# A change to a kernel

A Trainium2 kernel in raw Bass. Each change is traced through the code before it is run; then its result is given, and at the end why.

## The inputs

The reference program's inputs, by name, type and shape:

~~~text
L0_attn_x: float32 [4, 512, 128]
L0_attn_Wq: float32 [128, 128]
L0_attn_bq: float32 [128]
L0_attn_Wk: float32 [128, 128]
L0_attn_bk: float32 [128]
L0_attn_Wv: float32 [128, 128]
L0_attn_bv: float32 [128]
L0_attn_Wl: float32 [128, 128]
L0_attn_bl: float32 [128]
L0_attn_Wo: float32 [128, 128]
L0_attn_bo: float32 [128]
L0_ffn_W_r: float32 [128, 128]
L0_ffn_W_k: float32 [128, 128]
L0_ffn_W_v: float32 [128, 128]
L0_ffn_mu_r: float32 [128]
L0_ffn_mu_k: float32 [128]
~~~

## The kernel

This version passes the check below. Parts that the changes do not touch are left out, as marked.

~~~python
import concourse.bass as bass
from concourse import mybir
from contextlib import ExitStack
def sandwich_kernel(nc, x, Wq, bq, Wk, bk, Wv, bv, Wl, bl, Wo, bo, W_r, W_k, W_v, mu_r, mu_k, out):
    fp32 = mybir.dt.float32
    bf16 = mybir.dt.bfloat16
    u32 = mybir.dt.uint32
    ALU = mybir.AluOpType
    ACT = mybir.ActivationFunctionType
    AX = mybir.AxisListType
    ds = bass.ds
    NB, T, E = x.shape
    H = 16
    D = E // H
    P = 128
    NT = T // P
    GH = 4
    NG = H // GH
    BLK = NG * NT
    LEAD = 6
    PARTS = 3
    ROWS = PARTS * PARTS * D
    KMAX = 96
    KEXP = KMAX + PARTS
    QUAD = 32
    SCALE = float(D) ** -0.5
    EPS = 1e-5
    MINUS_ONES = 0xBF80BF80
    ctx = ExitStack()
    with ctx:
        def sb(name, shape, dt=fp32):
            return ctx.enter_context(nc.sbuf_tensor(name, shape, dt))
        def pb(name, shape, dt=fp32):
            return ctx.enter_context(nc.psum_tensor(name, shape, dt))
        def sem(name):
            return ctx.enter_context(nc.semaphore(name))
        q_scr = nc.dram_tensor("q_scr", [NB, PARTS, D, H, T], bf16, kind="Internal").ap()
        k_scr = nc.dram_tensor("k_scr", [NB, PARTS, D, H, T], bf16, kind="Internal").ap()
        ident = sb("ident", [P, P])
        ident_b = sb("ident_b", [P, P], bf16)
        w_in = sb("w_in", [P, 9, E])
        WQ, WK, WV, WL, WO, WR, WKF, WVF = range(8)
        w_T = sb("w_T", [P, 5, E])
        T_WK, T_WV, T_WR, T_WKF, T_WVF = range(5)
        w_kl = sb("w_kl", [P, 2, E])
        vec = sb("vec", [P, 8])
        V_BQ, V_BK, V_BV, V_BL, V_MR, V_MK = range(6)
# ... lines 48 to 54 left out
        one = sb("one", [P, 1])
# ... lines 56 to 67 left out
        qr = sb("qr", [P, T])
        qp = sb("qp", [P, 2, PARTS, T], bf16)
        kf = sb("kf", [P, T])
        kr = sb("kr", [P, T])
        kp = sb("kp", [P, 2, PARTS, T], bf16)
        v_st = sb("v_st", [P, NB, NT * H * D])
        QS = [sb(f"QS{g}", [P, GH, T], bf16) for g in range(NG)]
        KS = [sb(f"KS{g}", [P, GH, T], bf16) for g in range(NG)]
# ... lines 76 to 78 left out
        MC = GH * NT
        mm = sb("mm", [P, P], bf16)
        mmT = sb("mmT", [PARTS * MC, P], bf16)
        pT = sb("pT", [P, 2, GH, T])
        o_sb = sb("o_sb", [P, T])
# ... lines 84 to 119 left out
        w_mix = sb("w_mix", [P, 5, E])
        w_cen = sb("w_cen", [P, 2, E])
        st_w = sb("st_w", [P, 2, 6])
        mv_w = sb("mv_w", [P, 2, 2])
        psA = pb("psA", [P, 2, 2, T])
        psB = pb("psB", [P, 2, T])
        psO = pb("psO", [P, T])
        psM = pb("psM", [P, T])
        psM_b = psM[:, :].bitcast(bf16)
        s_vec = sem("s_vec")
        s_w = [sem(f"s_w{i}") for i in range(8)]
        s_xin = [sem(f"s_xin{b}") for b in range(NB)]
        s_const = sem("s_const")
        s_ident = sem("s_ident")
        s_warm = sem("s_warm")
        s_padp = sem("s_padp")
        s_padv = sem("s_padv")
        s_wt = sem("s_wt")
        s_wtc = sem("s_wtc")
        s_wkl = sem("s_wkl")
        s_wklc = sem("s_wklc")
        s_bkl = sem("s_bkl")
        s_bklc = sem("s_bklc")
        s_wide = sem("s_wide")
        s_bo = sem("s_bo")
        s_boc = sem("s_boc")
        x_st = sem("x_st")
        x_ve = sem("x_ve")
        x_rs = sem("x_rs")
        x_h = sem("x_h")
        xT_rdy = sem("xT_rdy")
        xT_tak = sem("xT_tak")
        q_rdy = sem("q_rdy")
        q_tak = sem("q_tak")
        q_r1 = sem("q_r1")
        q_p1 = sem("q_p1")
        q_p2 = sem("q_p2")
        k_rdy = sem("k_rdy")
        k_tak = sem("k_tak")
        k_r1 = sem("k_r1")
        k_p1 = sem("k_p1")
        k_p2 = sem("k_p2")
        v_rdy = sem("v_rdy")
        v_tak = sem("v_tak")
        q_wr = [sem(f"q_wr{b}") for b in range(NB)]
        k_wr = [sem(f"k_wr{b}") for b in range(NB)]
        ld = [sem(f"ld{g}") for g in range(NG)]
        LW = PARTS + 1
        vg_rdy = sem("vg_rdy")
        a_rdy = sem("a_rdy")
        a_max = sem("a_max")
        m_p0 = sem("m_p0")
        m_r1 = sem("m_r1")
        m_p1 = sem("m_p1")
        m_p2 = sem("m_p2")
        m_rdy = sem("m_rdy")
        m_tak = sem("m_tak")
        m_in = sem("m_in")
        b_rdy = sem("b_rdy")
        e_rdy = sem("e_rdy")
        pv_done = sem("pv_done")
        o_tak = sem("o_tak")
        on_rdy = sem("on_rdy")
# ... lines 183 to 223 left out
        HALF = NT // 2
# ... lines 225 to 257 left out
        z_wr = sem("z_wr")
        z_bank = {"on": (psA[:, 0, 0, :], psA[:, 0, 1, :]), "oT": (psA[:, 1, 0, :], psA[:, 1, 1, :]),
                  "y": (psB[:, 0, :], psB[:, 1, :]), "x1T": (psM[:, :], psO[:, :])}
        z_bank.update({"r": z_bank["on"], "kf": z_bank["oT"], "f": z_bank["y"]})
        def z_cols(u):
            return slice(HALF * P * u, HALF * P * (u + 1))
        def z_tiles(u):
            return range(HALF * u, HALF * (u + 1))
        JOBS = [("F", "on-1", on_tak, NG, 0), ("M", "m1", m_tak, NG, 2), ("F", "oT", oT_tak, 1, 0),
# ... lines 267 to 270 left out
        PE_AT = {"on-1": (2, 1), "m1": (2, 4), "oT": (3, 0), "y": (3, 3), "on0": (5, 1), "m2": (6, 2),
                 "x1T": (8, 4), "on1": (9, 1), "m3": (10, 3), "r": (10, 4), "kf": (11, 3),
                 "f": (13, 0), "m4": (14, 3), "on2": (15, 0)}
        ACT_AT = {"o-1": (1, 1), "m1": (3, 0), "oT": (3, 1), "o0": (5, 0), "m2": (7, 0), "x1T": (9, 0),
                  "o1": (9, 0), "m3": (10, 1), "r": (11, 0), "kf": (12, 0), "o2": (13, 0),
                  "m4": (15, 0)}
        DVE_AT = {"on-1": (2, 0), "y": (3, 1), "y_stats0": (3, 1), "y_stats1": (3, 1), "on0": (5, 1),
# ... lines 278 to 281 left out
        def job_before(b, job, first, last):
            have = [j for j in JOBS if not (first and j[0] == "F") and not (last and j[0] == "L")]
            at = [j[1] for j in have].index(job)
            if not at:
                return (m_tak, 1) if first else (on_tak, b * NG - 1)
            _, _, taken, a, c = have[at - 1]
            return taken, b * a + c
        def later(n):
            return not isinstance(n, int) or n > 0
        TAIL = BLK - LEAD
        def score_bank(n, i, last):
            if last and n >= TAIL and i >= 2:
                return psA[:, 0, i - 2, :]
            return psB[:, i % 2, :]
        block = ctx.enter_context(nc.Block())
        @block.sync
        def _(sp):
            def load_x(b):
                sp.dma_start(x_all[:, b, :].rearrange("p (t c) -> p t c", t=NT),
                             x[b, :, :].rearrange("(t p) c -> p t c", p=P)).then_inc(s_xin[b], 16)
            load_x(0)
            for i, w in ((WQ, Wq), (WK, Wk), (WV, Wv), (WL, Wl)):
                sp.dma_start(w_in[:, i, :], w[:, :]).then_inc(s_w[i], 16)
            for i, v in ((V_BQ, bq), (V_BK, bk), (V_BV, bv), (V_BL, bl), (V_MR, mu_r), (V_MK, mu_k)):
                sp.dma_start(vec[:, i:i + 1], v.rearrange("(p a) -> p a", a=1)).then_inc(s_vec, 16)
            sp.dma_start(bo_row[:, :], bo.rearrange("(a n) -> a n", a=1)).then_inc(s_vec, 16)
            def write_part(b, i, scr, parts, made, written):
                sp.wait_ge(made, 2 * b + 2 if i == 0 else b + 1)
                sp.dma_start(scr[b, i, :, :, :].rearrange("d h n -> h d n"),
                             parts[:, b % 2, i, :]).then_inc(written[b], 16)
            def write_q(b, i):
                write_part(b, i, q_scr, qp, (q_tak, q_p1, q_p2)[i], q_wr)
            def write_k(b, i):
                write_part(b, i, k_scr, kp, (k_tak, k_p1, k_p2)[i], k_wr)
            def write_parts(b):
                for i in range(PARTS):
                    write_q(b, i)
                    write_k(b, i)
            def load_q(b, g):
                q_src = q_scr[ds(b, 1), :, :, GH * g:GH * (g + 1), :]
                for i in range(PARTS):
                    r = PARTS * D * i
                    sp.dma_start(QS[g][r:r + PARTS * D, :, :].rearrange("p h n -> p (h n)"),
                                 q_src[:, i:i + 1, :, :, :].rearrange("a i d h n -> a (i d) (h n)")
                                 .broadcast_to([PARTS, D, GH * T])).then_inc(ld[g], 16)
            def load_k(b, g):
                k_src = k_scr[ds(b, 1), :, :, GH * g:GH * (g + 1), :]
                sp.dma_start(KS[g][0:ROWS, :, :].rearrange("p h n -> p (h n)"),
                             k_src.rearrange("a i d h n -> a (i d) (h n)")
                             .broadcast_to([PARTS, PARTS * D, GH * T])).then_inc(ld[g], 16)
            def put_maxima(n, g):
                sp.wait_ge(m_tak, n + 1)
                sp.dma_start(QS[g][KMAX:KEXP, :, :].rearrange("p h n -> p (h n)"),
                             mmT[:, :]).then_inc(m_in, 16)
            def store(b):
                sp.wait_ge(out_rdy, b + 1)
                sp.dma_start(out[ds(b, 1), :, :].rearrange("a (t p) c -> (a p) t c", p=P),
                             out_sb[:, :, :]).then_inc(out_wr, 16)
            for b in range(1, NB):
                load_x(b)
            write_q(0, 0)
            write_k(0, 0)
            write_q(0, 1)
            write_q(0, 2)
            write_k(0, 1)
            write_k(0, 2)
            sp.wait_ge(q_wr[0], 16 * PARTS)
            for g in range(NG):
                sp.wait_ge(s_padp, (1, 4, 7, 10)[g])
                if g == 0:
                    sp.wait_ge(s_padv, 2)
                load_q(0, g)
                if g == 0:
                    sp.wait_ge(k_wr[0], 16 * PARTS)
                load_k(0, g)
            write_parts(1)
            put_maxima(0, 0)
            for b in range(2, NB):
                write_parts(b)
            for b in range(1, NB):
                sp.wait_ge(q_wr[b], 16 * PARTS)
                sp.wait_ge(k_wr[b], 16 * PARTS)
            def batch(b, first, last):
                for g in range(NG):
                    if g < NG - 1 or not last:
                        put_maxima(b * NG + (g + 1), (g + 1) % NG)
                    if not last:
                        sp.wait_ge(b_rdy, b * (BLK * GH) + GH * NT * (g + 1))
                        load_q(b + 1, g)
                        load_k(b + 1, g)
                if not first:
                    store(b - 1)
            batch(0, True, False)
            with sp.Fori(1, NB - 1) as i:
                batch(i, False, False)
            batch(NB - 1, False, True)
            for u in range(2):
                sp.wait_ge(z_out, u + 1)
                sp.dma_start(out[NB - 1, z_cols(u), :].rearrange("(t p) c -> p t c", p=P),
                             out_sb[:, HALF * u:HALF * (u + 1), :]).then_inc(z_wr, 16)
            sp.wait_ge(out_wr, 16 * (NB - 1))
            sp.wait_ge(z_wr, 16 * 2)
        @block.gpsimd
        def _(pool):
            steps = [0]
            def link(ins):
                steps[0] += 1
                ins.then_inc(s_const, 1)
                pool.wait_ge(s_const, steps[0])
# ... lines 391 to 393 left out
            nc.gpsimd.tensor_copy(ident_b[:, :], ident[:, :]).then_inc(s_ident, 1)
            for dst, value in ((neghalf, -0.5), (eps, EPS), (one, 1.0), (minus, -1.0)):
                last = nc.gpsimd.memset(dst[:, :], value)
            link(last)
            def copy(dst, src, free):
                return nc.gpsimd.tensor_tensor(dst, src, one[:, :].broadcast_to([P, free]), ALU.mult)
            def rstd_x(b):
                pool.wait_ge(x_st, (b + 1) * (2 * NT))
                nc.gpsimd.tensor_tensor(ve_x[:, b, :], mv_x[:, b, :, 1], eps[:, :],
                                        ALU.add).then_inc(x_ve, 1)
                pool.wait_ge(x_ve, b + 1)
                nc.gpsimd.tensor_tensor(rs_x[:, b, :], ve_x[:, b, :], neghalf[:, :],
                                        ALU.pow).then_inc(x_rs, 1)
            def scale_and_shift(b, stats, mv, ve, rs, nm, nb, v_sem, r_sem, m_sem, b_sem):
                pool.wait_ge(stats, (b + 1) * (2 * NT))
                nc.gpsimd.tensor_tensor(ve[:, :], mv[:, :, 1], eps[:, :], ALU.add).then_inc(v_sem, 1)
                nc.gpsimd.tensor_tensor(nm[:, :], mv[:, :, 0], minus[:, :], ALU.mult).then_inc(m_sem, 1)
                pool.wait_ge(v_sem, b + 1)
                nc.gpsimd.tensor_tensor(rs[:, :], ve[:, :], neghalf[:, :], ALU.pow).then_inc(r_sem, 1)
                pool.wait_ge(m_sem, b + 1)
                pool.wait_ge(r_sem, b + 1)
                nc.gpsimd.tensor_tensor(nb[:, :], nm[:, :], rs[:, :], ALU.mult).then_inc(b_sem, 1)
            def split_qk(b):
                for full, rest, parts, taken, r1, p2 in ((qf, qr, qp, q_tak, q_r1, q_p2),
                                                         (kf, kr, kp, k_tak, k_r1, k_p2)):
                    pool.wait_ge(taken, b * 2 + 2)
                    pool.wait_ge(p2, b)
                    nc.gpsimd.tensor_tensor(rest[:, :], full[:, :], parts[:, b % 2, 0, :],
                                            ALU.subtract).then_inc(r1, 1)
                for rest, parts, p1, p2 in ((qr, qp, q_p1, q_p2), (kr, kp, k_p1, k_p2)):
                    pool.wait_ge(p1, b + 1)
                    nc.gpsimd.tensor_tensor(parts[:, b % 2, 2, :], rest[:, :], parts[:, b % 2, 1, :],
                                            ALU.subtract).then_inc(p2, 1)
            def v_group(b, g, first):
                if not first:
                    pool.wait_ge(pv_done, b * BLK + (NT * (g + 1) - BLK))
                v = v_st[:, ds(b, 1), :].rearrange("p a (t h d) -> p (a t) h d", t=NT, h=H)
                nc.gpsimd.tensor_tensor(Vg[:, g, :, :, 0:D], v[:, :, GH * g:GH * (g + 1), :],
                                        one[:, :].unsqueeze(2).unsqueeze(3).broadcast_to([P, NT, GH, D]),
                                        ALU.mult).then_inc(vg_rdy, 1)
            pads = [0]
            def pad(ap, value):
                pads[0] += 1
                nc.gpsimd.memset(ap.rearrange("p h n -> p (h n)").bitcast(u32), value)\
                    .then_inc(s_padp, 1)
                pool.wait_ge(s_padp, pads[0])
            def split_maxima(n, g):
                pool.wait_ge(a_max, (n + 1) * (2 * NT))
                if later(n):
                    pool.wait_ge(m_rdy, n)
                m, r = mx[:, g % 2, :], mr[:, g % 2, :]
                copy(mm[:, 0:MC], m, MC).then_inc(m_p0, 1)
                pool.wait_ge(m_p0, n + 1)
                nc.gpsimd.tensor_tensor(r, m, mm[:, 0:MC], ALU.subtract).then_inc(m_r1, 1)
                pool.wait_ge(m_r1, n + 1)
                copy(mm[:, MC:2 * MC], r, MC).then_inc(m_p1, 1)
                pool.wait_ge(m_p1, n + 1)
                nc.gpsimd.tensor_tensor(mm[:, 2 * MC:3 * MC], r, mm[:, MC:2 * MC],
                                        ALU.subtract).then_inc(m_p2, 1)
            pad(QS[0][64:KMAX, :, :], 0)
            rstd_x(0)
            link(nc.gpsimd.memset(mm[:, :], 0.0))
            link(nc.gpsimd.memset(ones_row[:, :], 1.0))
            for g in range(1, NG):
                pad(QS[g][64:KMAX, :, :], 0)
                pad(KS[g][64:KMAX, :, :], 0)
                pad(KS[g][KMAX:KEXP, :, :], MINUS_ONES)
                if g == 2:
                    rstd_x(1)
                    pool.wait_ge(x_rs, 2)
            link(nc.gpsimd.memset(Vg[:, :, :, :, :].rearrange("p g t h c -> p (g t h c)"), 0.0))
            link(nc.gpsimd.memset(Vg[:, :, :, :, D:D + 1], 1.0))
            link(nc.gpsimd.memset(xs[:, 0:1], 0.0))
            for b in range(2, NB):
                rstd_x(b)
            split_qk(1)
            pool.wait_ge(v_tak, 1)
            for g in range(NG):
                v_group(0, g, True)
            split_qk(2)
            split_maxima(0, 0)
            split_qk(3)
            def batch(b, first, last):
                if not first:
                    v_group(b, NG - 1, False)
# ... lines 479 to 501 left out
                if not first:
                    finish(b - 1)
            def normalise_rows(e, src, dst, rs, nb, shifts, done, before):
                pool.wait_ge(shifts, e + 1)
                if before is not None and later(e):
                    pool.wait_ge(before, e)
                nc.gpsimd.tensor_tensor(idle_p[:, :], one[:, :], one[:, :], ALU.mult)
                for t in range(NT):
                    last = nc.gpsimd.tensor_scalar(dst[:, t, :], src[:, t, :], rs[:, t:t + 1],
                                                   nb[:, t:t + 1], ALU.mult, ALU.add)
                last.then_inc(done, 1)
            def add_x(e):
                pool.wait_ge(y_z, e + 1)
                nc.gpsimd.tensor_tensor(x1[:, :, :].rearrange("p t c -> p (t c)"),
                                        x_all[:, ds(e, 1), :].rearrange("p a n -> p (a n)"),
                                        zy[:, :, :].rearrange("p t c -> p (t c)"),
                                        ALU.add).then_inc(x1_rdy, 1)
            def subtract_previous(e):
                pool.wait_ge(x1T_tak, e + 1)
                nc.gpsimd.tensor_tensor(dx[:, :], xs[:, 1:1 + T], xs[:, 0:T],
                                        ALU.subtract).then_inc(d_rdy, 1)
            def add_one(e):
                pool.wait_ge(r_tak, e + 1)
                nc.gpsimd.tensor_tensor(rr[:, :], er[:, :], one[:, :].broadcast_to([P, NT * E]),
                                        ALU.add).then_inc(r_add, 1)
            def square(e):
                pool.wait_ge(kf_tak, e + 1)
                nc.gpsimd.tensor_tensor(kact[:, :], krelu[:, :], krelu[:, :],
                                        ALU.mult).then_inc(ka_rdy, 1)
            def finish(e):
                scale_and_shift(e, f_st, mv_f, ve_f, rs_f, nm_f, nb_f, f_ve, f_rs, f_nm, f_nb)
                normalise_rows(e, f_sb, zf, rs_f, nb_f, f_nb, f_z, out_rdy)
                pool.wait_ge(f_z, e + 1)
                if later(e):
                    pool.wait_ge(out_wr, e * 16)
                nc.gpsimd.tensor_tensor(out_sb[:, :, :], x1[:, :, :], zf[:, :, :],
                                        ALU.add).then_inc(out_rdy, 1)
# ... lines 539 to 542 left out
            def z_rstd(u, stats, mv, ve, rs, v_sem, r_sem):
                h = slice(HALF * u, HALF * (u + 1))
                pool.wait_ge(stats, 2 * HALF * (u + 1))
                nc.gpsimd.tensor_tensor(ve[:, h], mv[:, h, 1], eps[:, h], ALU.add).then_inc(v_sem, 1)
                pool.wait_ge(v_sem, u + 1)
                nc.gpsimd.tensor_tensor(rs[:, h], ve[:, h], neghalf[:, h], ALU.pow).then_inc(r_sem, 1)
# ... lines 549 to 559 left out
        def _(act):
# ... lines 561 to 563 left out
            nc.scalar.copy(w_T[:, 0:4, :].rearrange("p a n -> p (a n)"), psA[:, 0, 0, :])\
                .then_inc(s_wtc, 1)
            nc.scalar.copy(w_T[:, 4, :], psA[:, 0, 1, 0:E]).then_inc(s_wtc, 1)
            def take_xT(b):
                act.wait_ge(xT_rdy, b + 1)
                if b >= 2:
                    act.wait_ge(v_rdy, b - 1)
                nc.scalar.copy(xhT[:, b % 2, :], psB[:, 0, :]).then_inc(xT_tak, 1)
            def take_parts(b, ps, full, parts, bias, ready, r1, taken, written):
                act.wait_ge(ready, b + 1)
                if b >= 1:
                    act.wait_ge(r1, b)
                if b >= 2:
                    act.wait_ge(written[b - 2], 16 * PARTS)
                nc.scalar.activation(full[:, :], ps[:, :], ACT.Identity, bias=bias).then_inc(taken, 1)
                nc.scalar.activation(parts[:, b % 2, 0, :], ps[:, :], ACT.Identity,
                                     bias=bias).then_inc(taken, 1)
            def take_q(b):
                take_parts(b, psO, qf, qp, vec[:, V_BQ:V_BQ + 1], q_rdy, q_r1, q_tak, q_wr)
            def take_k(b):
                take_parts(b, psM, kf, kp, b_kl[:, 0:1], k_rdy, k_r1, k_tak, k_wr)
            def second_part(b, rest, parts, r1, p1):
                act.wait_ge(r1, b + 1)
                nc.scalar.copy(parts[:, b % 2, 1, :], rest[:, :]).then_inc(p1, 1)
            def take_v(b):
                act.wait_ge(v_rdy, b + 1)
                nc.scalar.copy(v_st[:, b, :], psB[:, 1, :]).then_inc(v_tak, 1)
# ... lines 591 to 599 left out
            def take_maxima(n, bank=psM_b):
                act.wait_ge(m_rdy, n + 1)
                if later(n):
                    act.wait_ge(m_in, n * 16)
                nc.scalar.copy(mmT[:, :], bank[0:PARTS * MC, 0:P]).then_inc(m_tak, 1)
            act.wait_ge(s_bo, 1)
            for t in range(NT):
                last = nc.scalar.copy(bout[:, t, :], psA[:, 1, 1, 0:E])
            last.then_inc(s_boc, 1)
            def take_first_maxima(_):
                take_maxima(0, psB[:, 0, :].bitcast(bf16))
            def second_q(b):
                second_part(b, qr, qp, q_r1, q_p1)
            def second_k(b):
                second_part(b, kr, kp, k_r1, k_p1)
# ... lines 615 to 620 left out
            def take_o(n):
                act.wait_ge(pv_done, (n + 1) * NT)
                if later(n):
                    act.wait_ge(on_rdy, n)
                nc.scalar.copy(o_sb[:, :], psO[:, :]).then_inc(o_tak, 1)
            def take_oT(e):
                act.wait_ge(oT_rdy, e + 1)
                nc.scalar.copy(oT[:, :], psM[:, :]).then_inc(oT_tak, 1)
            def take_x1T(e):
                act.wait_ge(x1T_rdy, e + 1)
                nc.scalar.copy(xs[:, 1:1 + T], psM[:, :]).then_inc(x1T_tak, 1)
            def take_kf(e):
                act.wait_ge(kf_rdy, e + 1)
                nc.scalar.activation(krelu[:, :], psM[:, :], ACT.Relu).then_inc(kf_tak, 1)
            def take_r(e):
                act.wait_ge(r_rdy, e + 1)
                nc.scalar.activation(er[:, :], psM[:, :], ACT.Exp, scale=-1.0).then_inc(r_tak, 1)
            def exponentials(b, n, i, last):
                act.wait_ge(b_rdy, b * (BLK * GH) + (n * GH + i + 1))
                if n >= 2 or later(b):
                    act.wait_ge(pv_done, b * BLK + (n - 1))
                nc.scalar.activation(pT[:, n % 2, i, :], score_bank(n, i, last), ACT.Exp,
                                     scale=SCALE).then_inc(e_rdy, 1)
            def batch(b, first, last):
                for n in range(BLK):
                    take_results(b, n, 0, first, last)
                    exponentials(b, n, 0, last)
                    exponentials(b, n, 1, last)
                    take_results(b, n, 1, first, last)
                    exponentials(b, n, 2, last)
                    exponentials(b, n, 3, last)
# ... lines 652 to 676 left out
            def z_take_x1T(u):
                act.wait_ge(z_xT, u + 1)
                nc.scalar.copy(xs[:, 1 + HALF * P * u:1 + HALF * P * (u + 1)],
                               z_bank["x1T"][u][:, z_cols(u)]).then_inc(z_xs, 1)
            def z_take_r(u):
                act.wait_ge(z_r, u + 1)
                nc.scalar.activation(er[:, z_cols(u)], z_bank["r"][u][:, z_cols(u)], ACT.Exp,
                                     scale=-1.0).then_inc(z_er, 1)
            def z_add_one(u):
                act.wait_ge(z_er, u + 1)
                nc.scalar.activation(rr[:, z_cols(u)], er[:, z_cols(u)], ACT.Identity,
                                     bias=one[:, :]).then_inc(z_add, 1)
            def z_take_k(u):
                act.wait_ge(z_kf, u + 1)
                nc.scalar.activation(krelu[:, z_cols(u)], z_bank["kf"][u][:, z_cols(u)],
                                     ACT.Relu).then_inc(z_relu, 1)
# ... lines 693 to 707 left out
        def _(dve):
            def tile_stats(src, st, s, tiles):
                for t in tiles:
                    nc.vector.bn_stats(st[:, t, :], src(t)).then_inc(s[0], 1)
            def stats(src, st, mv, s, left=range(NT)):
                tile_stats(src, st, s, left)
                dve.wait_ge(s[0], s[1] * (2 * NT) + NT)
                nc.vector.memset(idle[:, :], 0.0)
                for t in range(NT):
                    nc.vector.bn_aggr(mv[:, t, :], st[:, t, :]).then_inc(s[0], 1)
            def x_stats(b):
                dve.wait_ge(s_xin[b], 16)
                stats(lambda t: x_all[:, b, E * t:E * (t + 1)], st_x[:, b, :, :], mv_x[:, b, :, :], (x_st, b))
            def x_normalise(b):
                dve.wait_ge(x_rs, b + 1)
                for t in range(NT):
                    last = nc.vector.tensor_scalar(xh[:, b, t, :], x_all[:, b, E * t:E * (t + 1)],
                                                   mv_x[:, b, t, 0:1], rs_x[:, b, t:t + 1],
                                                   ALU.subtract, ALU.mult)
                last.then_inc(x_h, 1)
            def split_first(full, rest, parts, taken, r1, p1, p2):
                dve.wait_ge(taken, 2)
                nc.vector.tensor_tensor(rest[:, :], full[:, :], parts[:, 0, 0, :],
                                        ALU.subtract).then_inc(r1, 1)
                dve.wait_ge(r1, 1)
                nc.vector.tensor_copy(parts[:, 0, 1, :], rest[:, :]).then_inc(p1, 1)
                dve.wait_ge(p1, 1)
                nc.vector.tensor_tensor(parts[:, 0, 2, :], rest[:, :], parts[:, 0, 1, :],
                                        ALU.subtract).then_inc(p2, 1)
            def pad(ap, value):
                nc.vector.memset(ap.rearrange("p h n -> p (h n)").bitcast(u32), value)\
                    .then_inc(s_padv, 1)
            nc.vector.memset(warm[:, :], 0.0).then_inc(s_warm, 1)
            x_stats(0)
            x_normalise(0)
            pad(KS[0][64:KMAX, :, :], 0)
            pad(KS[0][KMAX:KEXP, :, :], MINUS_ONES)
            dve.wait_ge(s_vec, 16 * 7)
            dve.wait_ge(s_bkl, 2)
            nc.vector.tensor_tensor(b_kl[:, 0:1], psA[:, 1, 1, 0:1], vec[:, V_BL:V_BL + 1],
                                    ALU.add).then_inc(s_bklc, 1)
            nc.vector.tensor_tensor(b_kl[:, 1:2], psA[:, 1, 1, 1:2], vec[:, V_BL:V_BL + 1],
                                    ALU.add).then_inc(s_bklc, 1)
            x_stats(1)
            split_first(qf, qr, qp, q_tak, q_r1, q_p1, q_p2)
            dve.wait_ge(s_bklc, 2)
            nc.vector.tensor_copy(bvl_wide[:, :], b_kl[:, 1:2].broadcast_to([P, P])).then_inc(s_wide, 1)
            split_first(kf, kr, kp, k_tak, k_r1, k_p1, k_p2)
            x_normalise(1)
            x_stats(2)
            x_stats(3)
            x_normalise(2)
            x_normalise(3)
            def maxima(group, a, g, h, u, free):
                dve.wait_ge(a_rdy, a * 2 + (u + 1))
                if h == 0 and u == 0 and free:
                    dve.wait_ge(m_p2, group - 1)
                c = NT * h + 2 * u
                nc.vector.tensor_reduce(out=mx[:, g % 2, c:c + 2], in_=psA[:, u, :, :],
                                        axis=AX.X, op=ALU.max).then_inc(a_max, 1)
            def normalise(n, g, oq_read):
                dve.wait_ge(on_rdy, n + 1)
                o = psM[:, :].rearrange("p (t h c) -> p t h c", t=NT, h=GH)
                nc.vector.reciprocal(rsum[:, :, :], o[:, :, :, D]).then_inc(o_rec, 1)
                dve.wait_ge(o_rec, n + 1)
                if oq_read is not None:
                    dve.wait_ge(oT_rdy, oq_read)
                nc.vector.tensor_tensor(oq[:, :, GH * g:GH * (g + 1), :], o[:, :, :, 0:D],
                                        rsum[:, :, :].unsqueeze(3).broadcast_to([P, NT, GH, D]),
                                        ALU.mult).then_inc(on_tak, 1)
            for a in range(LEAD):
                for u in range(2):
                    maxima(a // GH, a, a // GH, a % GH, u, False)
            def take_y(e):
                dve.wait_ge(y_rdy, e + 1)
                nc.vector.tensor_tensor(ysb[:, :, :].rearrange("p t c -> p (t c)"), psM[:, :],
                                        bout[:, :, :].rearrange("p t c -> p (t c)"),
                                        ALU.add).then_inc(y_tak, 1)
                dve.wait_ge(y_tak, e + 1)
            def y_stats(e, first):
                src, to = (lambda t: ysb[:, t, :]), (y_st, e)
                if first:
                    tile_stats(src, st_y, to, range(HALF))
                else:
                    stats(src, st_y, mv_y, to, range(HALF, NT))
            def x1_stats(e, first):
                src, to = (lambda t: x1[:, t, :]), (x1_st, e)
                if first:
                    dve.wait_ge(x1_rdy, e + 1)
                    tile_stats(src, st_1, to, range(HALF))
                else:
                    stats(src, st_1, mv_1, to, range(HALF, NT))
            def mix(e, dst, mu, s):
                dve.wait_ge(d_rdy, e + 1)
                nc.vector.scalar_tensor_tensor(out=dst[:, :], in0=dx[:, :], scalar=vec[:, mu:mu + 1],
                                               in1=xs[:, 0:T], op0=ALU.mult, op1=ALU.add).then_inc(s, 1)
            def take_f(e):
                dve.wait_ge(f_rdy, e + 1)
                dve.wait_ge(r_rec, (e + 1) * NT)
                nc.vector.tensor_tensor(f_sb[:, :, :].rearrange("p t c -> p (t c)"), psM[:, :],
                                        er[:, :], ALU.mult).then_inc(f_tak, 1)
                dve.wait_ge(f_tak, e + 1)
            def f_stats(e, first):
                src, to = (lambda t: f_sb[:, t, :]), (f_st, e)
                if first:
                    tile_stats(src, st_f, to, range(HALF))
                else:
                    stats(src, st_f, mv_f, to, range(HALF, NT))
            def sigmoid_part(e, t):
                dve.wait_ge(r_add, e + 1)
                nc.vector.reciprocal(er[:, E * t:E * (t + 1)], rr[:, E * t:E * (t + 1)])\
                    .then_inc(r_rec, 1)
            def batch(b, first, last):
                for n in range(BLK):
                    ahead = n + LEAD
                    g, h = ahead // GH % NG, ahead % GH
                    for u in range(2):
                        if ahead < BLK or not last:
                            maxima(b * NG + ahead // GH, b * BLK + ahead, g, h, u,
                                   u == 0 and (ahead >= 2 * GH or not first))
                        after_maxima(b, n, u, first)
                    if last and n == BLK - LEAD:
                        last_weights()
# ... lines 831 to 882 left out
            def z_normalise(u):
                dve.wait_ge(z_on, u + 1)
                h = slice(HALF * u, HALF * (u + 1))
                o = z_bank["on"][u][:, z_cols(u)].rearrange("p (t h c) -> p t h c", t=HALF, h=GH)
                nc.vector.reciprocal(rsum[:, h, :], o[:, :, :, D]).then_inc(z_rec, 1)
                dve.wait_ge(z_rec, u + 1)
                nc.vector.tensor_tensor(oq[:, h, GH * (NG - 1):H, :], o[:, :, :, 0:D],
                                        rsum[:, h, :].unsqueeze(3).broadcast_to([P, HALF, GH, D]),
                                        ALU.mult).then_inc(z_oq, 1)
            def z_stats(u, src, st, mv, s):
                for t in z_tiles(u):
                    nc.vector.bn_stats(st[:, t, :], src(t)).then_inc(s, 1)
                dve.wait_ge(s, 2 * HALF * u + HALF)
                for t in z_tiles(u):
                    nc.vector.bn_aggr(mv[:, t, :], st[:, t, :]).then_inc(s, 1)
            def z_y(u):
                return lambda t: z_bank["y"][u][:, E * t:E * (t + 1)]
            def z_take_y(u):
                dve.wait_ge(z_yp, u + 1)
                z_stats(u, z_y(u), st_y, mv_y, z_yst)
            def z_scale_add(u, src, rs, other, dst, scales, done):
                dve.wait_ge(scales, u + 1)
                for t in z_tiles(u):
                    last = nc.vector.scalar_tensor_tensor(out=dst[:, t, :], in0=src(t),
                                                          scalar=rs[:, t:t + 1], in1=other(t),
                                                          op0=ALU.mult, op1=ALU.add)
                last.then_inc(done, 1)
            def z_take_x1(u):
                z_scale_add(u, z_y(u), rs_y, lambda t: x_all[:, e, E * t:E * (t + 1)], x1, z_yrs, z_x1)
                dve.wait_ge(z_x1, u + 1)
                z_stats(u, lambda t: x1[:, t, :], st_1, mv_1, z_1st)
            def z_write(u):
                dve.wait_ge(z_fc, u + 1)
                z_scale_add(u, lambda t: zf[:, t, :], rs_f, lambda t: x1[:, t, :], out_sb, z_frs, z_out)
            def z_normalise_x1(u):
                dve.wait_ge(z_1rs, u + 1)
                for t in z_tiles(u):
                    last = nc.vector.tensor_scalar(x1h[:, t, :], x1[:, t, :], mv_1[:, t, 0:1],
                                                   rs_1[:, t:t + 1], ALU.subtract, ALU.mult)
                last.then_inc(z_1h, 1)
            def z_take_gate(u):
                dve.wait_ge(z_add, u + 1)
                nc.vector.reciprocal(er[:, z_cols(u)], rr[:, z_cols(u)]).then_inc(z_gate, 1)
            def z_take_f(u):
                dve.wait_ge(z_fp, u + 1)
                dve.wait_ge(z_gate, u + 1)
                h = slice(HALF * u, HALF * (u + 1))
                nc.vector.tensor_tensor(f_sb[:, h, :].rearrange("p t c -> p (t c)"),
                                        z_bank["f"][u][:, z_cols(u)], er[:, z_cols(u)],
                                        ALU.mult).then_inc(z_f, 1)
                dve.wait_ge(z_f, u + 1)
                z_stats(u, lambda t: f_sb[:, t, :], st_f, mv_f, z_fst)
# ... lines 935 to 948 left out
        def _(pe):
            def keep_warm(count):
                for _ in range(count):
                    nc.tensor.matmul(psA[:, 1, 0, :], warm[:, 0:P], warm[:, :], start=True, stop=True)
# ... lines 953 to 959 left out
            def product_by_tile(lhs, rhs, ready):
                for t in range(NT):
                    last = nc.tensor.matmul(psM[:, E * t:E * (t + 1)], lhs[:, P * t:P * (t + 1)], rhs,
                                            start=True, stop=True)
                last.then_inc(ready, 1)
            def transposes(src, ready):
                for t in range(NT):
                    last = nc.tensor.transpose(psM[:, P * t:P * (t + 1)], src(t), ident[:, :])
                last.then_inc(ready, 1)
            def job_xT(e):
                pe.wait_ge(x_h, e + 1)
                for t in range(NT):
                    last = nc.tensor.transpose(psB[:, 0, P * t:P * (t + 1)], xh[:, e, t, :], ident[:, :])
                last.then_inc(xT_rdy, 1)
            def job_q(e):
                pe.wait_ge(xT_tak, e + 1)
                if e:
                    pe.wait_ge(q_tak, 2 * e)
                nc.tensor.matmul(psO[:, :], w_in[:, WQ, :], xhT[:, e % 2, :], start=True, stop=True)\
                    .then_inc(q_rdy, 1)
            def job_k(e):
                if e:
                    pe.wait_ge(k_tak, 2 * e)
                nc.tensor.matmul(psM[:, :], w_kl[:, 0, :], xhT[:, e % 2, :], start=True, stop=True)\
                    .then_inc(k_rdy, 1)
            def job_v(e):
                if e:
                    pe.wait_ge(v_tak, e)
                for t in range(NT):
                    last = nc.tensor.matmul(psB[:, 1, E * t:E * (t + 1)], xhT[:, e % 2, P * t:P * (t + 1)],
                                            w_kl[:, 1, :], start=True, stop=True)
                last.then_inc(v_rdy, 1)
            def job_m(n, bank=psM_b):
                pe.wait_ge(m_p2, n + 1)
                nc.tensor.transpose(bank[:, 0:P], mm[:, :], ident_b[:, :]).then_inc(m_rdy, 1)
            def job_on(n):
                pe.wait_ge(o_tak, n + 1)
                transposes(lambda t: o_sb[:, P * t:P * (t + 1)], on_rdy)
            def job_oT(e):
                pe.wait_ge(on_tak, (e + 1) * NG)
                transposes(lambda t: oq[:, t, :, :].rearrange("p h d -> p (h d)"), oT_rdy)
            def job_y(e):
                pe.wait_ge(oT_tak, e + 1)
                product_by_tile(oT, w_in[:, WO, :], y_rdy)
            def job_x1T(e):
                pe.wait_ge(x1_h, e + 1)
                transposes(lambda t: x1h[:, t, :], x1T_rdy)
            def job_kf(e):
                pe.wait_ge(xk_rdy, e + 1)
                nc.tensor.matmul(psM[:, :], w_T[:, T_WKF, :], xk[:, :], start=True, stop=True)\
                    .then_inc(kf_rdy, 1)
            def job_r(e):
                pe.wait_ge(xr_rdy, e + 1)
                product_by_tile(xr, w_T[:, T_WR, :], r_rdy)
            def job_f(e):
                pe.wait_ge(ka_rdy, e + 1)
                product_by_tile(kact, w_T[:, T_WVF, :], f_rdy)
            def scores_for_maxima(e, a, g, h, u, j, free=False):
                if u == 0 and j == 0 and h == 0:
                    pe.wait_ge(ld[g], (e + 1) * (16 * LW))
                if j == 0 and not free:
                    pe.wait_ge(a_max, a * 2 + (u - 1))
                t = 2 * u + j
                score = nc.tensor.matmul(psA[:, u, j, :], QS[g][0:KMAX, h, P * t:P * (t + 1)],
                                         KS[g][0:KMAX, h, :], start=True, stop=True)
                if j == 1:
                    score.then_inc(a_rdy, 1)
            def scores_for_exponentials(b, n, i, later_tile, last):
                g, t = n // NT, n % NT
                if t == 0 and i == 0:
                    pe.wait_ge(m_in, b * (16 * NG) + 16 * (g + 1))
                if last and n >= TAIL and i >= 2 and n == TAIL:
                    if i == 2:
                        pe.wait_ge(a_max, 2 * BLK * NB)
                elif last and (n > TAIL or n == TAIL and i >= 2):
                    pe.wait_ge(e_rdy, b * (BLK * GH) + (n * GH + i - 3))
                elif later_tile:
                    pe.wait_ge(e_rdy, b * (BLK * GH) + (n * GH + i - 1))
                nc.tensor.matmul(score_bank(n, i, last), KS[g][0:KEXP, i, P * t:P * (t + 1)],
                                 QS[g][0:KEXP, i, :], start=True, stop=True).then_inc(b_rdy, 1)
            def times_v(b, n, later_group):
                g, t = n // NT % NG, n % NT
                if t == 0:
                    pe.wait_ge(vg_rdy, b * NG + (n // NT + 1))
                    if later_group:
                        pe.wait_ge(o_tak, b * NG + n // NT)
                pe.wait_ge(e_rdy, b * (BLK * GH) + GH * (n + 1))
                for i in range(GH):
                    last = nc.tensor.matmul(psO[QUAD * i:QUAD * (i + 1), :], Vg[:, g, t, i, :],
                                            pT[:, n % 2, i, :], start=(t == 0), stop=(t == NT - 1))
                last.then_inc(pv_done, 1)
# ... lines 1051 to 1053 left out
            for j in range(2):
                nc.tensor.matmul(psA[:, 1, 0, E * j:E * (j + 1)], w_T[:, T_WK + j, :], w_in[:, WL, :],
                                 start=True, stop=True).then_inc(s_wkl, 1)
            job_q(0)
            pe.wait_ge(s_vec, 16 * 7)
            for j in range(2):
                nc.tensor.matmul(psA[:, 1, 1, j:j + 1], w_in[:, WL, :], vec[:, V_BK + j:V_BK + j + 1],
                                 start=True, stop=True).then_inc(s_bkl, 1)
            pe.wait_ge(s_wklc, 1)
            job_k(0)
# ... lines 1064 to 1066 left out
            pe.wait_ge(s_const, 5)
            nc.tensor.matmul(psA[:, 1, 1, 0:E], bvl_wide[:, :], w_in[:, WO, :], start=True, stop=False)
            nc.tensor.matmul(psA[:, 1, 1, 0:E], ones_row[:, :], bo_row[:, :], start=False,
                             stop=True).then_inc(s_bo, 1)
            keep_warm(8)
            job_xT(1)
            job_q(1)
            job_k(1)
            LEAD_JOBS = {(0, 0): (("xT", 2), ("v", 1),),
# ... lines 1076 to 1095 left out
                def jobs(n, place):
                    for kind, name, _, _, _ in JOBS:
                        if PE_AT[name] == (n, place) and not (first and kind == "F") \
                                and not (last and kind == "L"):
                            pe.wait_ge(*job_before(b, name, first, last))
                            run_job(name)
                def run_job(name):
                    if name.startswith("on"):
                        job_on(b * NG + int(name[2:]))
                    elif name.startswith("m"):
                        job_m(b * NG + int(name[1:]))
                    else:
                        {"oT": job_oT, "y": job_y, "x1T": job_x1T, "r": job_r, "kf": job_kf,
                         "f": job_f}[name](b - 1)
                for n in range(BLK):
                    ahead = n + LEAD
                    def for_maxima(u, j):
                        if ahead < BLK or not last:
                            scores_for_maxima(b + ahead // BLK, b * BLK + ahead, ahead // GH % NG,
                                              ahead % GH, u, j)
                    def for_exponentials(i):
                        scores_for_exponentials(b, n, i, i > 1 or n > 0 or not first, last)
# ... lines 1118 to 1135 left out
            def times_v_before(b, n, first):
                if n:
                    times_v(b, n - 1, n > 1 or not first)
                else:
                    times_v(b - 1, BLK - 1, True)
# ... lines 1141 to 1145 left out
            times_v(e, BLK - 1, True)
            def z_transposes(u, bank, src, ready):
                for t in z_tiles(u):
                    last = nc.tensor.transpose(z_bank[bank][u][:, P * t:P * (t + 1)], src(t), ident[:, :])
                last.then_inc(ready, 1)
            def z_product_by_tile(u, bank, *terms, ready):
                for t in z_tiles(u):
                    for i, (lhs, rhs) in enumerate(terms):
                        last = nc.tensor.matmul(z_bank[bank][u][:, E * t:E * (t + 1)], lhs(t), rhs,
                                                start=(i == 0), stop=(i == len(terms) - 1))
                last.then_inc(ready, 1)
# ... lines 1157 to 1168 left out
            def z_x1T(u):
                pe.wait_ge(z_1h, u + 1)
                z_transposes(u, "x1T", lambda t: x1h[:, t, :], z_xT)
            def z_product_r(u):
                pe.wait_ge(z_xs, u + 1)
                z_product_by_tile(u, "r", (lambda t: xs[:, 1 + P * t:1 + P * (t + 1)], w_mix[:, 0, :]),
                                  (lambda t: xs[:, P * t:P * (t + 1)], w_mix[:, 1, :]), ready=z_r)
            def z_product_k(u):
                for i in range(2):
                    c = HALF * P * u + (1 - i)
                    last = nc.tensor.matmul(z_bank["kf"][u][:, z_cols(u)], w_mix[:, 2 + i, :],
                                            xs[:, c:c + HALF * P], start=(i == 0), stop=(i == 1))
                last.then_inc(z_kf, 1)
# ... lines 1182 to 1192 left out
_INS = ["x", "Wq", "bq", "Wk", "bk", "Wv", "bv", "Wl", "bl", "Wo", "bo"]
_FFN = ["W_r", "W_k", "W_v", "mu_r", "mu_k"]
def kernel(**inputs):
# ... lines 1196 to 1201 left out
    for name in ["L0_attn_" + n for n in _INS] + ["L0_ffn_" + n for n in _FFN]:
        a = _np.ascontiguousarray(inputs[name])
        arrays[f"in_{name}_dram"] = a
        args.append(nc.dram_tensor(f"in_{name}_dram", a.shape, _mybir.dt.from_np(a.dtype),
                                   kind="ExternalInput").ap())
    shape = inputs["L0_attn_x"].shape
    args.append(nc.dram_tensor("out_dram", shape, _mybir.dt.float32, kind="ExternalOutput").ap())
# ... lines 1209 to 1212 left out
~~~

## The check

Each version is built for the chip and then run in the instruction-level simulator with its race detector on. The run must end, and the outputs must be finite and agree with the reference within bounds. A version can fail by a data race, a semaphore race, a deadlock, NaN or inf, wrong values, a read of memory that it has not written, or a refusal by the build. The simulator fills memory that was never written with NaN and refuses most reads of bytes that still belong to an earlier tile.

## Change 1, to the kernel above

~~~diff
--- before.py
+++ after.py
@@ -20,8 +20,8 @@
     LEAD = 6
     PARTS = 3
     ROWS = PARTS * PARTS * D
-    KMAX = 96
-    KEXP = KMAX + PARTS
+    KEXP = ROWS + PARTS
+    PAD = 64
     QUAD = 32
     SCALE = float(D) ** -0.5
     EPS = 1e-5
@@ -132,8 +132,7 @@
         s_const = sem("s_const")
         s_ident = sem("s_ident")
         s_warm = sem("s_warm")
-        s_padp = sem("s_padp")
-        s_padv = sem("s_padv")
+        s_pad = sem("s_pad")
         s_wt = sem("s_wt")
         s_wtc = sem("s_wtc")
         s_wkl = sem("s_wkl")
@@ -164,7 +163,7 @@
         q_wr = [sem(f"q_wr{b}") for b in range(NB)]
         k_wr = [sem(f"k_wr{b}") for b in range(NB)]
         ld = [sem(f"ld{g}") for g in range(NG)]
-        LW = PARTS + 1
+        LW = 1 + PARTS
         vg_rdy = sem("vg_rdy")
         a_rdy = sem("a_rdy")
         a_max = sem("a_max")
@@ -318,20 +317,19 @@
                     write_q(b, i)
                     write_k(b, i)
             def load_q(b, g):
-                q_src = q_scr[ds(b, 1), :, :, GH * g:GH * (g + 1), :]
+                src = q_scr[ds(b, 1), :, :, GH * g:GH * (g + 1), :]
+                sp.dma_start(QS[g][0:ROWS, :, :].rearrange("p h n -> p (h n)"),
+                             src.rearrange("a i d h n -> (a i d) (h n)").unsqueeze(1)
+                             .broadcast_to([PARTS * D, PARTS, GH * T])).then_inc(ld[g], 16)
+            def load_k(b, g):
+                src = k_scr[ds(b, 1), :, :, GH * g:GH * (g + 1), :]
                 for i in range(PARTS):
                     r = PARTS * D * i
-                    sp.dma_start(QS[g][r:r + PARTS * D, :, :].rearrange("p h n -> p (h n)"),
-                                 q_src[:, i:i + 1, :, :, :].rearrange("a i d h n -> a (i d) (h n)")
-                                 .broadcast_to([PARTS, D, GH * T])).then_inc(ld[g], 16)
-            def load_k(b, g):
-                k_src = k_scr[ds(b, 1), :, :, GH * g:GH * (g + 1), :]
-                sp.dma_start(KS[g][0:ROWS, :, :].rearrange("p h n -> p (h n)"),
-                             k_src.rearrange("a i d h n -> a (i d) (h n)")
-                             .broadcast_to([PARTS, PARTS * D, GH * T])).then_inc(ld[g], 16)
+                    sp.dma_start(KS[g][r:r + PARTS * D, :, :].rearrange("p h n -> p (h n)"),
+                                 src.rearrange("a j d h n -> (a d) j (h n)")).then_inc(ld[g], 16)
             def put_maxima(n, g):
                 sp.wait_ge(m_tak, n + 1)
-                sp.dma_start(QS[g][KMAX:KEXP, :, :].rearrange("p h n -> p (h n)"),
+                sp.dma_start(QS[g][ROWS:KEXP, :, :].rearrange("p h n -> p (h n)"),
                              mmT[:, :]).then_inc(m_in, 16)
             def store(b):
                 sp.wait_ge(out_rdy, b + 1)
@@ -347,9 +345,7 @@
             write_k(0, 2)
             sp.wait_ge(q_wr[0], 16 * PARTS)
             for g in range(NG):
-                sp.wait_ge(s_padp, (1, 4, 7, 10)[g])
-                if g == 0:
-                    sp.wait_ge(s_padv, 2)
+                sp.wait_ge(s_pad, NG)
                 load_q(0, g)
                 if g == 0:
                     sp.wait_ge(k_wr[0], 16 * PARTS)
@@ -431,12 +427,6 @@
                 nc.gpsimd.tensor_tensor(Vg[:, g, :, :, 0:D], v[:, :, GH * g:GH * (g + 1), :],
                                         one[:, :].unsqueeze(2).unsqueeze(3).broadcast_to([P, NT, GH, D]),
                                         ALU.mult).then_inc(vg_rdy, 1)
-            pads = [0]
-            def pad(ap, value):
-                pads[0] += 1
-                nc.gpsimd.memset(ap.rearrange("p h n -> p (h n)").bitcast(u32), value)\
-                    .then_inc(s_padp, 1)
-                pool.wait_ge(s_padp, pads[0])
             def split_maxima(n, g):
                 pool.wait_ge(a_max, (n + 1) * (2 * NT))
                 if later(n):
@@ -450,17 +440,18 @@
                 pool.wait_ge(m_p1, n + 1)
                 nc.gpsimd.tensor_tensor(mm[:, 2 * MC:3 * MC], r, mm[:, MC:2 * MC],
                                         ALU.subtract).then_inc(m_p2, 1)
-            pad(QS[0][64:KMAX, :, :], 0)
+            def pad(g):
+                nc.gpsimd.memset(KS[g][PAD:KEXP, :, :].rearrange("p h n -> p (h n)").bitcast(u32),
+                                 MINUS_ONES).then_inc(s_pad, 1)
+                pool.wait_ge(s_pad, g + 1)
+            pad(0)
             rstd_x(0)
             link(nc.gpsimd.memset(mm[:, :], 0.0))
             link(nc.gpsimd.memset(ones_row[:, :], 1.0))
             for g in range(1, NG):
-                pad(QS[g][64:KMAX, :, :], 0)
-                pad(KS[g][64:KMAX, :, :], 0)
-                pad(KS[g][KMAX:KEXP, :, :], MINUS_ONES)
-                if g == 2:
-                    rstd_x(1)
-                    pool.wait_ge(x_rs, 2)
+                pad(g)
+            rstd_x(1)
+            pool.wait_ge(x_rs, 2)
             link(nc.gpsimd.memset(Vg[:, :, :, :, :].rearrange("p g t h c -> p (g t h c)"), 0.0))
             link(nc.gpsimd.memset(Vg[:, :, :, :, D:D + 1], 1.0))
             link(nc.gpsimd.memset(xs[:, 0:1], 0.0))
@@ -734,14 +725,9 @@
                 dve.wait_ge(p1, 1)
                 nc.vector.tensor_tensor(parts[:, 0, 2, :], rest[:, :], parts[:, 0, 1, :],
                                         ALU.subtract).then_inc(p2, 1)
-            def pad(ap, value):
-                nc.vector.memset(ap.rearrange("p h n -> p (h n)").bitcast(u32), value)\
-                    .then_inc(s_padv, 1)
             nc.vector.memset(warm[:, :], 0.0).then_inc(s_warm, 1)
             x_stats(0)
             x_normalise(0)
-            pad(KS[0][64:KMAX, :, :], 0)
-            pad(KS[0][KMAX:KEXP, :, :], MINUS_ONES)
             dve.wait_ge(s_vec, 16 * 7)
             dve.wait_ge(s_bkl, 2)
             nc.vector.tensor_tensor(b_kl[:, 0:1], psA[:, 1, 1, 0:1], vec[:, V_BL:V_BL + 1],
@@ -1020,8 +1006,8 @@
                 if j == 0 and not free:
                     pe.wait_ge(a_max, a * 2 + (u - 1))
                 t = 2 * u + j
-                score = nc.tensor.matmul(psA[:, u, j, :], QS[g][0:KMAX, h, P * t:P * (t + 1)],
-                                         KS[g][0:KMAX, h, :], start=True, stop=True)
+                score = nc.tensor.matmul(psA[:, u, j, :], QS[g][0:ROWS, h, P * t:P * (t + 1)],
+                                         KS[g][0:ROWS, h, :], start=True, stop=True)
                 if j == 1:
                     score.then_inc(a_rdy, 1)
             def scores_for_exponentials(b, n, i, later_tile, last):
~~~

### Trace

1. Hunks in order.
- Constants: `KMAX` goes; `KEXP = ROWS + PARTS`; `PAD = 64`.
- Semaphores: `s_padp` and `s_padv` become one `s_pad`.
- `LW = 1 + PARTS`: still 4.
- `load_q`: one DMA into `QS[g][0:ROWS]` with a broadcast middle dim. `load_k`: three DMAs into `KS[g][r:r+PARTS*D]` with a rearranged source. Both increment `ld[g]`.
- `put_maxima`: destination becomes `QS[g][ROWS:KEXP]`.
- First loads on SP: wait `s_pad >= NG`.
- Pool: the old `pad` goes; the new `pad(g)` sets `KS[g][PAD:KEXP]` to `MINUS_ONES`; `rstd_x(1)` moves after the loop.
- DVE: `pad` and its two calls go.
- PE: `scores_for_maxima` contracts over `0:ROWS`.

2. Numbers. The weights are `[P, E]` tiles used as `w[:, :]`, so E = 128, D = 8, ROWS = 72, KEXP = 75, and `PARTS * D` = 24. `MC` = 16 with NT = 4 (T = 512 fills one bank). `GH * T` = 2048.

3. Semaphore `ld[g]`. Before: 3 q DMAs and 1 k DMA. After: 1 q DMA and 3 k DMAs. Each adds 16, so 64 per batch. `pe.wait_ge(ld[g], (e + 1) * (16 * LW))` needs 64, 128, and so on up to 64·NB. Only the full count meets it, since the next batch's loads are issued behind `sp.wait_ge(b_rdy, ...)`. This holds.

4. Semaphore `s_pad`. `pad(0)` to `pad(3)` each increment by 1, and pool waits for g + 1 after each. SP waits for 4 before each `load_q(0, g)`. Can pool reach 4 without SP? Between `pad(0)` and `pad(1)` stands `rstd_x(0)`, which waits on `x_st` from DVE's `x_stats(0)`, fed by `load_x(0)`, issued first on SP. No cycle. The memset covers partitions 64..74 and `load_k` trip i = 2 overwrites 48..71; the wait on 4 orders that write after the memset, leaving −1 on 72..74.

5. Moved `rstd_x(1)`. It waits `x_st >= 16` from `x_stats(1)`, which on DVE follows `s_vec` and `s_bkl`; those come from SP's early DMAs and PE's `job_q(0)` stretch. It now sits after all pads, so `s_pad` does not depend on it. The `s_const` links keep their count: `mm` and `ones_row` memsets stay in place. The removed DVE block carried no waits, only increments of `s_padv`, whose only printed waiter is also removed.

6. Operand legality. The memset starts at partition 64 and spans 11 partitions, a quadrant start like the 64 and 96 used before. The matmuls start at partition 0 with K = 72 or 75. `put_maxima` writes partitions 72..74 by DMA; its source `mmT` `[48, 128]` has 6144 elements, and 3 × 2048 = 6144. The source patterns of the loads are on the DRAM side: `(a i d)` merges because the stride of i is D·H·T and the stride of d is H·T; `(h n)` is contiguous; `(a d)` merges with a of size 1. The Trainium skill, DMA: Bandwidth & Descriptors, states that a source may repeat elements as a broadcast, which covers the zero-stride middle dim. Element counts: q gives 24·3·2048 = 72 rows; k gives 8·3·2048 = 24 rows. Whether the builder accepts these exact forms is not decided by printed lines; nothing printed points to a refusal.

7. Who writes what the matmuls read? `QS[g][0:72]` by `load_q`, `QS[g][72:75]` by `put_maxima`, ordered through `m_in`. `KS[g][0:72]` by `load_k`, `KS[g][72:75]` by `pad`. PE's order after `pad` runs through `s_pad`, SP, and `ld[g]`. Rows 75 and above are no longer read. No unwritten read. `put_maxima` writes 72..74 while `scores_for_maxima` reads only 0..71 and `load_q` writes only 0..71, so these are disjoint. The reuse of 72..74 for the next batch rests on the same `m_tak` chain, which the change does not alter; the placing of `take_maxima` is in `take_results`, left out.

8. Row pairing in the old version. QS row 24i + 8j + d held q part i, dim d. KS row 24a + 8j + d held k part j, dim d. Each row multiplied the same d, and all nine part pairs appeared, so the sum was q·k.

9. Row pairing in the new version, q side. The source is `[(i d), c, (h n)]` with c the broadcast copy of size 3. Destination row = (8i + d)·3 + c = 24i + 3d + c, holding q part i, dim d.
- Row 0: q0[d0]. Row 1: q0[d0]. Row 2: q0[d0]. Row 3: q0[d1].
- Row 37 = 24 + 3·4 + 1: q1[d4].
- Row 71 = 48 + 21 + 2: q2[d7].

10. Row pairing, k side. `q_scr` and `k_scr` are `[NB, PARTS, D, H, T]`, so in `"a j d h n -> (a d) j (h n)"` j is the part and d the dim. The source is `[d, j, (h n)]`, written to rows r + 3d + j with r = 24i.
- Row 0: k0[d0]. Row 1: k1[d0]. Row 2: k2[d0]. Row 3: k0[d1].
- Row 37: i = 1, d = 4, j = 1: k1[d4].
- Row 71: k2[d7].
Does each row pair equal dims? Row 24i + 3d + j holds q_i[d] and k_j[d]. All nine pairs appear for each d, and the sum equals q·k. The suspicion of a mismatched layout closes.

11. Maxima rows. `mm` columns are part·16 + 4h + t, transposed to `mmT` rows; flattened, row p of the destination gets (h, t, 128 tokens), matching `(h n)`. Against −1 on KS rows 72..74 this subtracts the three parts of the maximum. `0xBF80BF80` is two bf16 values of −1. `scores_for_exponentials` reads `0:KEXP`, now 75 rows, and gets score minus maximum as before.

12. The three `load_k` DMAs write disjoint partitions 0..23, 24..47, 48..71. Their reload for batch b + 1 follows `sp.wait_ge(b_rdy, b * (BLK * GH) + GH * NT * (g + 1))`; for b = 0, g = 0 that is 16, the last exponential-score matmul of group 0. The maxima matmuls of that group are issued earlier on PE, and the Trainium skill, TensorE: Matmul & The Clock Gate, states that matmuls complete in program order. For g = 0 the first `load_k` still follows the `k_wr[0]` wait, and `load_q` follows `q_wr[0]`. Descriptor counts are a few dozen per DMA.

13. Left-out parts (`after_maxima`, `batch`, `kernel`, `last_weights`, `take_results`) are not examined; the diff shows no use of `KMAX` remaining in printed lines.

14. Weighing. Counts, ordering, coverage of read rows and pairing all hold. The riskiest new access is `load_k` trip i = 2 overwriting partitions 64..71 after the pool memset, closed by `sp.wait_ge(s_pad, NG)`. A residual risk is a builder refusal of the new DMA source forms or the destination at partition 72. The forecast is a pass.

Verdict before the run: it passes the check (chance of passing: 80 in 100).

### Result

The version passed the check. It also gave the right result on a Trainium2 chip.

## Why change 1 passed

A near version failed with a data race:

~~~text
RaceCondition: Serialization hazard (Pool instruction with Q7 core 0 writing SBUF partitions 64-79 then Pool instruction with Q7 core 4 writing SBUF partitions 64-79): the earlier instruction is Pool instruction #13 and engine Pool is only synchronized with Pool instructions through #12 when the current instruction issues; two Q7 cores both reading, or both writing, the same 16 SBUF partitions at the same time can corrupt data and hang the Pool engine (seen on trn2 hardware). Make the Pool engine wait for the earlier instruction's completion before it issues the current one.
Earlier instruction:
[cut]
~~~

From that version to this one:

~~~diff
--- before.py
+++ after.py
@@ -444,4 +444,5 @@
                 nc.gpsimd.memset(KS[g][PAD:KEXP, :, :].rearrange("p h n -> p (h n)").bitcast(u32),
                                  MINUS_ONES).then_inc(s_pad, 1)
+                pool.wait_ge(s_pad, g + 1)
             pad(0)
             rstd_x(0)
~~~

The fragile spot is the new Pool `pad(g)`. Its memset on `KS[g][PAD:KEXP, :, :]` starts at partition 64 and covers 64..74.

The deciding rule comes from the message: two Q7 cores must not both write the same 16 SBUF partitions at once. Cores are counted from the operand's start partition, so core 0 serves 64-79 in the memset, while core 4 serves them in an instruction that starts at partition 0. The Trainium skill, GPSIMD Engine Reference, adds that consecutive Pool instructions are no barrier between cores.

`pool.wait_ge(s_pad, g + 1)` holds Pool until the memset completes. The near version lacks only this line. Its message shows core 0 and then core 4 writing 64-79, with Pool synchronized through #12 and not #13. The message is cut, so the pair is likely `pad(0)` and the `tensor_tensor` into `ve_x[:, b, :]` in `rstd_x(0)`. That add waits only on `x_st`, a VectorE count. The two write different tensors, so the hazard needs no shared bytes.

The original kernel was protected by `pool.wait_ge(s_padp, pads[0])`.

The data side holds too. Row 24i + 3d + j pairs q part i with k part j at the same d. `sp.wait_ge(s_pad, NG)` orders `load_k`'s write of 48..71 after the memset. The passing version was also right on a chip; no chip result is shown for the near version.

The trace in hindsight. Steps 9 and 10 (row pairing), 3 (64 per batch on `ld[g]`) and 4 (`s_pad` reaching 4) decided the forecast, and their numbers recount.

The trace missed the risk that the near version shows. Step 4 noted that pool "waits for g + 1 after each" and named `rstd_x(0)` as the neighbour, but tested only for a cycle. Step 6 checked the start at 64 only for legality. Step 14 therefore ranked `load_k` over rows 64..71 as riskiest.

Step 7's reuse of rows 72..74 rested on the left-out `take_results`, and step 2 inferred E, T and NT. The result settles the open doubts on the DMA source forms and the destination at partition 72.

To carry over. When a change adds or moves a Pool instruction whose operand does not start at partition 0, work out which Q7 core serves each 16 partitions in it and in its Pool neighbours. Where different cores would write the same 16 partitions, even of different tensors, find the completion wait between the two instructions.
